# A change to a kernel

A Trainium2 kernel in raw Bass. Each change is traced through the code before it is run; then its result is given, and at the end why.

## The inputs

From the reference program:

~~~python
kernel_name = 'mk_adj_resnorm_d2_adj_r2_73db6b'
~~~

The reference program's inputs, by name, type and shape:

~~~text
x: float32 [8, 1024, 256]
adj: float32 [1024, 1024]
L0_gnn_Wq: float32 [256, 256]
L0_gnn_Wk: float32 [256, 256]
L0_gnn_Wv: float32 [256, 256]
L1_gnn_Wq: float32 [256, 256]
L1_gnn_bq: float32 [256]
L1_gnn_Wk: float32 [256, 256]
L1_gnn_bk: float32 [256]
L1_gnn_Wv: float32 [256, 256]
L1_gnn_bv: float32 [256]
L1_gnn_Wo: float32 [256, 256]
L1_gnn_bo: float32 [256]
~~~

## The kernel

This version passes the check below.

~~~python
from contextlib import ExitStack
import numpy as np
import concourse.bass as bass
from concourse import mybir
ALU = mybir.AluOpType
ACT = mybir.ActivationFunctionType
F32 = mybir.dt.float32
F32R = mybir.dt.float32r
B, N, D, H = 8, 1024, 256, 8
HD = D // H
P = 128
C = D // P
T = N // P
HALF = 512
TH = HALF // P
HPG = P // HD
HG = H // HPG
GQ = 256
QT = GQ // P
UPG = QT * HPG
GROUPS = HG * (N // GQ)
UNITS = GROUPS * UPG
MASK = 1.0e9
EPS = 1e-5
QSCALE = -1.0 / float(np.sqrt(np.float32(HD)))
RING = 6
SUMS, COLS = 6, 7
WO_BANK = (COLS, COLS, 1, SUMS)
TURN_AT = 6
PARTS = 3
NRING = 3
ADJ = 4
def job_list():
    jobs = [("xT", c, q) for q in range(2) for c in range(C)]
    jobs += [("G", 0, m) for m in range(C)]
    jobs += [("v0", p) for p in range(T // 2)]
    jobs += [("rel", 0, m) for m in range(T)]
    jobs += [("G", 1, m) for m in range(C)]
    jobs += [("out", 0, t) for t in range(TH)]
    jobs += [("rel", 1, m) for m in range(TURN_AT)]
    jobs += [("x1T", 0, c) for c in range(C)]
    jobs += [("rel", 1, m) for m in range(TURN_AT, T)]
    jobs += [("qk", 0, 0), ("qk", 0, 1)]
    jobs += [("out", 1, t) for t in range(TH)]
    jobs += [("qk", 0, 2), ("v1", 0, 0)]
    jobs += [("x1T", 1, c) for c in range(C)]
    jobs += [("v1", 0, 1)]
    jobs += [("qk", 1, 0), ("qk", 1, 1), ("v1", 1, 0), ("v1", 1, 1)]
    jobs += [("qk", 1, 2), ("qk", 0, 3), ("qk", 1, 3)]
    return jobs
JOBS = job_list()
CUT = [name for name in JOBS if name[0] not in ("out", "v1")]
INDEX = {name: i for i, name in enumerate(JOBS)}
LATE = ("qk", 1, 3)
FIRST_BANK = (5 - (len(JOBS) - 2)) % RING
def bank(name):
    return SUMS if name == LATE else (INDEX[name] + FIRST_BANK) % RING
def done(name):
    return INDEX[name] + 1
def cut_high(name):
    return CUT.index(name) + 1
def act_copies_second(u):
    g, r = divmod(u, UPG)
    return r == 3 or (g >= 6 and r == 2)
def out_bank(g):
    return SUMS if g < GROUPS - 1 else 2
def unit(u):
    g, r = divmod(u, UPG)
    hg, qp = divmod(g, N // GQ)
    qi, j = divmod(r, HPG)
    return g, hg, qp * GQ, qi, j
def build(nc, x, adj, wq0, wk0, wv0, wq1, bq1, wk1, bk1, wv1, bv1, wo1, bo1, out):
    with ExitStack() as ctx:
        def sb(name, shape, dt=F32):
            return ctx.enter_context(nc.sbuf_tensor(name, shape, dt))
        def sem(name):
            return ctx.enter_context(nc.semaphore(name))
        PS = ctx.enter_context(nc.psum_tensor("PS", [P, 8, HALF], F32))
        def overlay(size, *sets):
            found = []
            for one in sets:
                with ExitStack() as place:
                    for name, shape, dt in one:
                        found.append(place.enter_context(nc.sbuf_tensor(name, shape, dt)))
            sb(sets[0][0][0] + "_place", [P, size])
            return found
        negmask = sb("negmask", [P, T, N])
        A0 = sb("A0", [P, 2, C, D], F32R)
        wv0T = sb("wv0T", [P, 2, C, D], F32R)
        w1 = sb("w1", [P, 3, 2, C, D], F32R)
        wo = sb("wo", [P, C, D])
        bqc = sb("bqc", [P, C])
        bkc = sb("bkc", [P, C])
        bvb = sb("bvb", [P, D])
        bob = sb("bob", [P, D])
        ident = sb("ident", [P, P])
        ones = sb("ones", [P, HD])
        pick = sb("pick", [P, 1])
        mhalf = sb("mhalf", [P, T])
        minus = sb("minus", [P, T])
        eps = sb("eps", [P, T])
        xs, x1Tal = overlay(T * D, [("xs", [P, T, D], F32)], [("x1Tal", [P, C, HALF], F32R)])
        x1 = sb("x1", [P, T, D])
        qhi = QO = sb("QO", [P, HG, N])
        qlo = sb("qlo", [P, HG, N])
        k0 = sb("k0", [P, 2, N])
        QS = sb("QS", [P, 2, HPG, GQ])
        KS0 = sb("KS0", [P, HPG, N])
        vs, v0h = overlay(T * D, [("vs", [P, T, D], F32)], [("v0h", [P, T, D], F32R)])
        KS1, adjr, sq, rf = overlay(
            HPG * N,
            [("KS1", [P, HPG, N], F32)],
            [("adjr", [P, ADJ, HALF], F32),
             ("sq", [P, 2, HALF], F32),
             ("rf", [P, 2, HALF], F32)])
        pt, nr, rel, xT, v0l, k1, G, x1Ta, _, x1Tb = overlay(
            2 * HPG * T * GQ + NRING * N,
            [("pt", [P, 2, HPG, T, GQ], F32), ("nr", [P, NRING, N], F32)],
            [("rel", [P, 2, T, HALF], F32R),
             ("xT", [P, 2, C, N], F32R),
             ("v0l", [P, T, D], F32R),
             ("k1", [P, 2, N], F32),
             ("G", [P, 2, C, HALF], F32R),
             ("x1Ta", [P, C, HALF], F32R)],
            [("before_x1Tb", [P, 2 * T * HALF], F32), ("x1Tb", [P, 2, C, HALF], F32R)])
        stats = sb("stats", [P, T, 6])
        nsq = sb("nsq", [P, T])
        rnorm = sb("rnorm", [P, T])
        mv = sb("mv", [P, T, 2])
        rstd = sb("rstd", [P, T])
        shift = sb("shift", [P, T])
        least = sb("least", [P, UNITS])
        rowsum = sb("rowsum", [P, UNITS])
        rrow = sb("rrow", [P, UPG])
        v0 = (v0h, v0l)
        x1T = ((x1Ta[:], x1Tal[:]), (x1Tb[:, 0], x1Tb[:, 1]))
        sums = QO[:, HG - 1, HALF:N]
        rexp = k0[:, 0, 0:QT * P].rearrange("p (q j d) -> p q j d", q=QT, j=HPG)
        rT = k0[:, 1, 0:GQ]
        w0, w1in = [pt[:, 0, k, 0:6].rearrange("p (w c) d -> p w c d", c=C) for k in range(2)]
        passed = sem("passed")
        w0_in = sem("w0_in")
        w1_in = sem("w1_in")
        wo_in = sem("wo_in")
        mask_in = [sem(f"mask_in{k}") for k in range(2)]
        stacks_ready = sem("stacks_ready")
        consts = sem("consts")
        setup_pe = sem("setup_pe")
        setup_high = sem("setup_high")
        setup_dve = sem("setup_dve")
        w1_high = sem("w1_high")
        w1_low = sem("w1_low")
        mask_ready = sem("mask_ready")
        x_in = sem("x_in")
        adj_in = [sem(f"adj_in{k}") for k in range(ADJ)]
        bank_filled = sem("bank_filled")
        high = sem("high")
        drained = sem("drained")
        rel_cut = sem("rel_cut")
        squared = sem("squared")
        sums_added = sem("sums_added")
        sums_out = sem("sums_out")
        cols_ready = sem("cols_ready")
        nsq_ready = sem("nsq_ready")
        rnorm_ready = sem("rnorm_ready")
        stat_step = sem("stat_step")
        var_ready = sem("var_ready")
        pool_step = sem("pool_step")
        rstd_ready = sem("rstd_ready")
        x1_ready = sem("x1_ready")
        x1b_ready = sem("x1b_ready")
        q_scaled = sem("q_scaled")
        ks_in = [[sem(f"ks_in{g}{j}") for j in range(HPG)] for g in range(HG)]
        qs_in = [[sem(f"qs_in{g}{j}") for j in range(HPG)] for g in range(2)]
        scores = sem("scores")
        masked = sem("masked")
        probs = sem("probs")
        turned_a = sem("turned_a")
        turned_b = sem("turned_b")
        pt_a = sem("pt_a")
        pt_b = sem("pt_b")
        rrow_ready = sem("rrow_ready")
        rexp_ready = sem("rexp_ready")
        rT_filled = sem("rT_filled")
        rT_ready = sem("rT_ready")
        pv_done = sem("pv_done")
        o_ready = sem("o_ready")
        wo_filled = sem("wo_filled")
        wo_drained = sem("wo_drained")
        y_ready = sem("y_ready")
        out_done = sem("out_done")
        block = ctx.enter_context(nc.Block())
        xv = x.rearrange("b (t p) d -> b p t d", p=P)
        ov = out.rearrange("b (t p) d -> b p t d", p=P)
        adjv = adj.rearrange("(t p) n -> p t n", p=P)
        wview = lambda w: w.rearrange("(c p) e -> p c e", p=P)
        row = lambda v: v.rearrange("(a n) -> a n", a=1)
        K_LOADS = (32 * PARTS, 32 * HPG)
        Q_LOADS = 16 * PARTS
        def alone(eng, signal, value):
            eng.wait_ge(signal, value)
            eng.sem_inc(passed, 1)
        def load_x(sp, b):
            sp.dma_start(xs[:], xv[bass.ds(b, 1)].rearrange("o p t d -> p (o t) d")).then_inc(x_in, 16)
        def load_adj(sp, i):
            h, m = divmod(i, T)
            sp.dma_start(adjr[:, i % ADJ], adjv[:, m, h * HALF:(h + 1) * HALF]).then_inc(adj_in[i % ADJ], 16)
        def load_k(sp, hg, cols, inc):
            for j in range(HPG):
                for r in range(HPG if hg else PARTS):
                    sp.dma_start((KS1 if hg else KS0)[r * HD:(r + 1) * HD, j, cols],
                                 (k1 if hg else k0)[j * HD:(j + 1) * HD, r % 2, cols]).then_inc(ks_in[hg][j], inc)
        def load_q(sp, g):
            _, hg, q0, _, _ = unit(g * UPG)
            for j in range(HPG):
                for r, src in enumerate((qhi, qhi, qlo)):
                    sp.dma_start(QS[r * HD:(r + 1) * HD, g % 2, j, :],
                                 src[j * HD:(j + 1) * HD, hg, q0:q0 + GQ]).then_inc(qs_in[g % 2][j], 16)
        def load_first_q(sp):
            for j in range(HPG):
                for r, src in enumerate((qhi, qhi, qlo)):
                    sp.dma_start(QS[r * HD:(r + 1) * HD, :, j, :],
                                 src[j * HD:(j + 1) * HD, 0, 0:2 * GQ].rearrange("p (g q) -> p g q", g=2)) \
                      .then_inc(qs_in[0][j], 16)
        @block.sync
        def _(sp):
            for w, src in enumerate((wq0, wk0, wv0)):
                sp.dma_start(w0[:, w], wview(src)).then_inc(w0_in, 16)
            for w, src in enumerate((wq1, wk1, wv1)):
                sp.dma_start(w1in[:, w], wview(src)).then_inc(w1_in, 16)
            for dst, src in ((bqc, bq1), (bkc, bk1)):
                for c in range(C):
                    sp.dma_start(dst[:, c:c + 1], src[c * P:(c + 1) * P].rearrange("(p a) -> p a", a=1)) \
                      .then_inc(w1_in, 16)
            load_x(sp, 0)
            for k in range(2):
                tiles = slice(k * TH, (k + 1) * TH)
                sp.dma_start(negmask[:, tiles], adjv[:, tiles]).then_inc(mask_in[k], 16)
            sp.dma_start(wo[:], wview(wo1)).then_inc(wo_in, 16)
            for dst, src in ((bvb, bv1), (bob, bo1)):
                sp.dma_start(dst[:], row(src).to_broadcast([P, D])).then_inc(wo_in, 16)
            for i in range(ADJ):
                load_adj(sp, i)
            with sp.Fori(0, B) as b:
                for i in range(ADJ, 2 * T):
                    h0, m0 = divmod(i - ADJ, T)
                    sp.wait_ge(drained, 1 + b * len(JOBS) + done(("rel", h0, m0)))
                    load_adj(sp, i)
                first, second = slice(0, HALF), slice(HALF, N)
                sp.wait_ge(drained, 1 + b * len(JOBS) + done(("qk", 0, 0)))
                load_k(sp, 0, first, 16)
                sp.wait_ge(drained, 1 + b * len(JOBS) + done(("qk", 0, 1)))
                load_first_q(sp)
                sp.wait_ge(drained, 1 + b * len(JOBS) + done(("qk", 1, 0)))
                load_k(sp, 0, second, 16)
                sp.wait_ge(drained, 1 + b * len(JOBS) + done(("qk", 1, 2)))
                load_k(sp, 1, slice(0, N), 32)
                sp.wait_ge(drained, 1 + (b + 1) * len(JOBS))
                load_x(sp, (b + 1) % B)
                for g in range(2, GROUPS):
                    sp.wait_ge(scores, 1 + b * UNITS + (g - 1) * UPG)
                    load_q(sp, g)
                sp.wait_ge(scores, 1 + (b + 1) * UNITS)
                for i in range(ADJ):
                    load_adj(sp, i)
                sp.wait_ge(y_ready, (b + 1) * T)
                sp.dma_start(ov[bass.ds(b, 1)].rearrange("o p t d -> p (o t) d"), x1[:]).then_inc(out_done, 16)
            sp.wait_ge(x_in, (B + 1) * 16)
            for k in range(ADJ):
                sp.wait_ge(adj_in[k], (B * (2 * T // ADJ) + 1) * 16)
            sp.wait_ge(out_done, 16 + B * 16)
        def inverse_deviation(pool, b, k, tiles, steps):
            pool.wait_ge(var_ready, b * 4 + k + 1)
            pool.tensor_tensor(rstd[:, tiles], mv[:, tiles, 1], eps[:, tiles], ALU.add).then_inc(pool_step, 1)
            pool.wait_ge(pool_step, steps + 1)
            return pool.tensor_tensor(rstd[:, tiles], rstd[:, tiles], mhalf[:, tiles], ALU.pow)
        @block.gpsimd
        def _(pool):
            pool.memset(ident[:], 0.0).then_inc(pool_step, 1)
            pool.memset(pick[:], 0.0).then_inc(pool_step, 1)
            for dst, value in ((ones, 1.0), (mhalf, -0.5), (eps, EPS), (minus, -1.0)):
                pool.memset(dst[:], value).then_inc(consts, 1)
            pool.wait_ge(pool_step, 2)
            pool.affine_select(out=ident[:], in_=ident[:], compare_op=ALU.not_equal, fill=1.0, base=0,
                               pattern=[[-1, P]], channel_multiplier=1).then_inc(consts, 1)
            for g in range(HPG):
                pool.affine_select(out=pick[:], in_=pick[:], compare_op=ALU.not_equal, fill=1.0,
                                   base=-g * HD, pattern=[[0, 1]], channel_multiplier=1).then_inc(pool_step, 1)
                pool.wait_ge(pool_step, 3 + g)
            pool.memset(rnorm[:], 0.0).then_inc(consts, 1)
            first = 2 + HPG
            per = 7
            with pool.Fori(0, B) as b:
                for h in range(2):
                    tiles = slice(h * TH, (h + 1) * TH)
                    pool.wait_ge(nsq_ready, b * 2 + h + 1)
                    pool.tensor_tensor(rnorm[:, tiles], nsq[:, tiles], mhalf[:, tiles], ALU.pow) \
                        .then_inc(rnorm_ready, 1)
                    for k, part in enumerate((tiles,) if h == 0 else (slice(TH, T - 1), slice(T - 1, T))):
                        inverse_deviation(pool, b, h + k, part, first + b * per + h + k).then_inc(rstd_ready, 1)
                    if h == 0:
                        alone(pool, rstd_ready, b * 3 + 1)
                        for t in range(2):
                            pool.tensor_scalar(x1[:, t], x1[:, t], mv[:, t, 0:1], rstd[:, t:t + 1],
                                               ALU.subtract, ALU.mult).then_inc(x1_ready, 1)
                pool.wait_ge(wo_in, 16 * 3)
                for h in range(2):
                    for t in range(h * TH, (h + 1) * TH):
                        if t == h * TH:
                            pool.wait_ge(bank_filled, b * len(JOBS) + done(("x1T", h, C - 1)))
                        pool.tensor_tensor(x1[:, t], x1[:, t], bob[:], ALU.add).then_inc(x1b_ready, 1)
                for g in range(GROUPS):
                    pool.wait_ge(probs, b * UNITS + (g + 1) * UPG)
                    pool.tensor_tensor(rrow[:], rowsum[:, g * UPG:(g + 1) * UPG], minus[:], ALU.pow) \
                        .then_inc(rrow_ready, 1)
                    alone(pool, rT_filled, 1 + b * GROUPS + g)
                    alone(pool, rrow_ready, b * GROUPS + g + 1)
                    pool.tensor_copy(rexp, rrow[:].rearrange("p (q j a) -> p q j a", q=QT, a=1)
                                     .to_broadcast([P, QT, HPG, HD])).then_inc(rexp_ready, 1)
                steps = first + b * per + 3
                inverse_deviation(pool, b, 3, slice(0, T), steps).then_inc(pool_step, 1)
                pool.wait_ge(pool_step, steps + 2)
                pool.tensor_tensor(shift[:], mv[:, :, 0], rstd[:], ALU.mult).then_inc(pool_step, 1)
                pool.wait_ge(pool_step, steps + 3)
                pool.tensor_tensor(shift[:], shift[:], minus[:], ALU.mult).then_inc(pool_step, 1)
                alone(pool, pool_step, steps + 4)
                for t in range(T):
                    pool.tensor_scalar(x1[:, t], x1[:, t], rstd[:, t:t + 1], shift[:, t:t + 1],
                                       ALU.mult, ALU.add).then_inc(y_ready, 1)
        @block.tensor
        def _(pe):
            mm = nc.tensor.matmul
            for s in (pv_done, scores, rT_filled):
                pe.sem_inc(s, 1)
            def wait_drained(b, name):
                pe.wait_ge(drained, 1 + b * len(JOBS) + done(name))
            def start_job(b, name):
                i = INDEX[name]
                if i >= RING and name != LATE:
                    wait_drained(b, JOBS[i - RING])
                return PS[:, bank(name)]
            def three_passes(to, stationary, moving, first, final):
                for n, (r, k) in enumerate(((0, 0), (0, 1), (1, 0))):
                    last = mm(to, stationary(r), moving(k), start=first and n == 0, stop=final and n == 2)
                return last
            pe.wait_ge(consts, 6)
            pe.wait_ge(w0_in, 16 * 3)
            for m in range(C):
                for c in range(C):
                    mm(PS[:, m, 0:D], w0[:, 0, c, m * P:(m + 1) * P], w0[:, 1, c, :],
                       start=(c == 0), stop=(c == C - 1)).then_inc(setup_pe, 1)
                    nc.tensor.transpose(PS[:, 2 + m, c * P:(c + 1) * P], w0[:, 2, c, m * P:(m + 1) * P],
                                        ident[:]).then_inc(setup_pe, 1)
            pe.wait_ge(setup_dve, 2 * C)
            with pe.Fori(0, B) as b:
                pe.wait_ge(x_in, b * 16 + 16)
                for q in range(2):
                    for c in range(C):
                        to = start_job(b, ("xT", c, q))
                        for i in range(TH):
                            last = nc.tensor.transpose(to[:, i * P:(i + 1) * P],
                                                       xs[:, q * TH + i, c * P:(c + 1) * P], ident[:])
                        last.then_inc(bank_filled, 1)
                def project_g(h):
                    cols = slice(h * HALF, (h + 1) * HALF)
                    to = [start_job(b, ("G", h, m)) for m in range(C)]
                    for k in range(2):
                        if h == 0 and k == 1:
                            wait_drained(b, ("xT", C - 1, 0))
                        for m in range(C):
                            for c in range(C):
                                for r in range(2 - k):
                                    last = mm(to[m], A0[:, r, c, m * P:(m + 1) * P], xT[:, k, c, cols],
                                              start=(k == c == r == 0), stop=(k == 1 and c == C - 1))
                            if k == 1:
                                last.then_inc(bank_filled, 1)
                pe.wait_ge(high, b * len(CUT) + cut_high(("xT", C - 1, 0)))
                pe.wait_ge(wo_drained, 1 + b * (T // 2))
                project_g(0)
                wait_drained(b, ("xT", C - 1, 1))
                for p in range(T // 2):
                    to = start_job(b, ("v0", p))
                    for i in range(2):
                        for c in range(C):
                            t = 2 * p + i
                            last = three_passes(to[:, i * D:(i + 1) * D],
                                                lambda r: xT[:, r, c, t * P:(t + 1) * P],
                                                lambda k: wv0T[:, k, c, :], c == 0, c == C - 1)
                    last.then_inc(bank_filled, 1)
                def add_squares(h, m):
                    pe.wait_ge(squared, b * 2 * T + h * T + m + 1)
                    g = m % 4
                    mm(PS[g * HD:(g + 1) * HD, SUMS], ones[:], sq[:, m % 2],
                       start=(m < 4), stop=(m >= 4)).then_inc(sums_added, 1)
                def rel_tiles(h, tiles):
                    if tiles[0] == 0:
                        wait_drained(b, ("G", h, C - 1))
                    for m in tiles:
                        to = start_job(b, ("rel", h, m))
                        for c in range(C):
                            last = three_passes(to, lambda r: xT[:, r, c, m * P:(m + 1) * P],
                                                lambda k: G[:, k, c, :], c == 0, c == C - 1)
                        last.then_inc(bank_filled, 1)
                        if m >= 2:
                            add_squares(h, m - 2)
                def norm_columns(h):
                    pe.wait_ge(sums_out, b * 2 + h + 1)
                    for t in range(TH):
                        last = mm(PS[:, COLS, t:t + 1], sums[:, t * P:(t + 1) * P], pick[:],
                                  start=True, stop=True)
                    last.then_inc(cols_ready, 1)
                def out_tiles(h):
                    pe.wait_ge(rel_cut, b * 2 * T + (h + 1) * T)
                    for t in range(TH):
                        to = start_job(b, ("out", h, t))
                        for m in range(T):
                            last = three_passes(to[:, 0:D], lambda r: rel[:, r, m, t * P:(t + 1) * P],
                                                lambda k: v0[k][:, m, :], m == 0, m == T - 1)
                        last.then_inc(bank_filled, 1)
                        if t == 0:
                            norm_columns(h)
                def turn_x1(h):
                    pe.wait_ge(x1_ready, 1 + b * T + (h + 1) * TH)
                    for c in range(C):
                        to = start_job(b, ("x1T", h, c))
                        for i in range(TH):
                            last = nc.tensor.transpose(to[:, i * P:(i + 1) * P],
                                                       x1[:, h * TH + i, c * P:(c + 1) * P], ident[:])
                        last.then_inc(bank_filled, 1)
                def project_qk(h, parts):
                    for w in parts:
                        hg, q = divmod(w, 2)
                        to = start_job(b, ("qk", h, w))
                        for k in range(2):
                            if w == 0:
                                if k:
                                    wait_drained(b, ("x1T", h, C - 1))
                                else:
                                    pe.wait_ge(high, b * len(CUT) + cut_high(("x1T", h, C - 1)))
                            for c in range(C):
                                for r in range(2 - k):
                                    last = mm(to, w1[:, 0 if q else 1, r, c, hg * P:(hg + 1) * P],
                                              x1T[h][k][:, c, :], start=(k == c == r == 0),
                                              stop=(k == 1 and c == C - 1))
                        last.then_inc(bank_filled, 1)
                def values(h, pairs):
                    for p in pairs:
                        to = start_job(b, ("v1", h, p))
                        for i in range(2):
                            t = 2 * p + i
                            for c in range(C):
                                last = three_passes(to[:, i * D:(i + 1) * D],
                                                    lambda r: x1T[h][r][:, c, t * P:(t + 1) * P],
                                                    lambda k: w1[:, 2, k, c, :], c == 0, c == C - 1)
                        last.then_inc(bank_filled, 1)
                rel_tiles(0, range(T))
                project_g(1)
                add_squares(0, T - 2)
                add_squares(0, T - 1)
                wait_drained(b, ("v0", T // 2 - 1))
                out_tiles(0)
                rel_tiles(1, range(TURN_AT))
                turn_x1(0)
                rel_tiles(1, range(TURN_AT, T))
                pe.wait_ge(w1_high, 3)
                pe.wait_ge(w1_low, 3)
                project_qk(0, (0, 1))
                add_squares(1, T - 2)
                add_squares(1, T - 1)
                out_tiles(1)
                project_qk(0, (2,))
                values(0, (0,))
                turn_x1(1)
                values(0, (1,))
                project_qk(1, (0, 1))
                values(1, (0, 1))
                project_qk(1, (2,))
                project_qk(0, (3,))
                def score(u):
                    g, hg, q0, qi, j = unit(u)
                    if u >= 2:
                        pe.wait_ge(masked, b * UNITS + u - 1)
                    if qi == 0 and g % 2 == 0:
                        pe.wait_ge(qs_in[0][j], (b * (GROUPS // 2) + g // 2 + 1) * Q_LOADS)
                    if qi == 0 and g % 2 == 1 and g > 1:
                        pe.wait_ge(qs_in[1][j], (b * (GROUPS // 2 - 1) + g // 2) * Q_LOADS)
                    if qi == 0 and q0 == 0:
                        pe.wait_ge(ks_in[hg][j], (b + 1) * K_LOADS[hg])
                    for h in range(2):
                        last = mm(PS[:, 2 * (u % 2) + h], QS[:, g % 2, j, qi * P:(qi + 1) * P].bitcast(F32R),
                                  (KS1 if hg else KS0)[:, j, h * HALF:(h + 1) * HALF].bitcast(F32R),
                                  start=True, stop=True)
                    last.then_inc(scores, 1)
                def turn(u):
                    pe.wait_ge(probs, b * UNITS + u + 1)
                    for k, (free, done) in enumerate(((pt_a, turned_a), (pt_b, turned_b))):
                        pe.wait_ge(free, 1 + b * UNITS + u)
                        for i in range(TH):
                            t = k * TH + i
                            last = nc.tensor.transpose(PS[:, 4 + k, i * P:(i + 1) * P],
                                                       nr[:, u % NRING, t * P:(t + 1) * P], ident[:])
                        last.then_inc(done, 1)
                def outputs(g, t):
                    hg = unit(g * UPG)[1]
                    if t == 0:
                        pe.wait_ge(pt_a, 1 + b * UNITS + (g + 1) * UPG)
                        pe.wait_ge(pt_b, 1 + b * UNITS + (g + 1) * UPG)
                        if g < GROUPS - 1:
                            pe.wait_ge(o_ready, 1 + b * GROUPS + g)
                    for j in range(HPG):
                        h = hg * HPG + j
                        last = mm(PS[j * HD:(j + 1) * HD, out_bank(g), 0:GQ], vs[:, t, h * HD:(h + 1) * HD],
                                  pt[:, g % 2, j, t, :], start=(t == 0), stop=(t == T - 1))
                    if t == T - 1:
                        last.then_inc(pv_done, 1)
                def turn_rowsums(g):
                    pe.wait_ge(rexp_ready, b * GROUPS + g + 1)
                    pe.wait_ge(rT_ready, 1 + b * GROUPS + g)
                    for qi in range(QT):
                        last = nc.tensor.transpose(PS[:, COLS, qi * P:(qi + 1) * P],
                                                   rexp[:, qi].rearrange("p j d -> p (j d)"), ident[:])
                    last.then_inc(rT_filled, 1)
                def project_out(p):
                    if p == 0:
                        pe.wait_ge(wo_in, 16 * 3)
                    pe.wait_ge(o_ready, 1 + b * GROUPS + GROUPS // 2 + p + 1)
                    for i in range(2):
                        t = 2 * p + i
                        for c in range(C):
                            last = mm(PS[:, WO_BANK[p], i * D:(i + 1) * D], QO[:, c, t * P:(t + 1) * P],
                                      wo[:, c, :], start=(c == 0), stop=(c == C - 1))
                    last.then_inc(wo_filled, 1)
                pe.wait_ge(stacks_ready, 2)
                wait_drained(b, ("qk", 1, 1))
                score(0)
                wait_drained(b, ("v1", 1, 1))
                score(1)
                project_qk(1, (3,))
                wait_drained(b, ("qk", 0, 3))
                for u in range(UNITS):
                    g, r = divmod(u, UPG)
                    if u + 2 < UNITS:
                        score(u + 2)
                    if g >= 6 and r == 1:
                        project_out(g - 6)
                    turn(u)
                    if g >= 1:
                        if r == 4:
                            if g >= 6:
                                pe.wait_ge(wo_drained, 1 + b * (T // 2) + g - 5)
                            turn_rowsums(g - 1)
                        outputs(g - 1, r)
                for t in range(T):
                    if t == TH:
                        pe.wait_ge(wo_drained, 1 + b * (T // 2) + 2)
                        turn_rowsums(GROUPS - 1)
                    outputs(GROUPS - 1, t)
                project_out(2)
                project_out(3)
        @block.scalar
        def _(act):
            for s in (pt_a, rT_ready):
                act.sem_inc(s, 1)
            act.wait_ge(setup_pe, 2 * C * C)
            for m in range(C):
                act.activation(A0[:, 0, m, :], PS[:, m, 0:D], ACT.Copy).then_inc(setup_high, 1)
                act.activation(wv0T[:, 0, m, :], PS[:, 2 + m, 0:D], ACT.Copy).then_inc(setup_high, 1)
            act.wait_ge(w1_in, 16 * (3 + 2 * C))
            act.wait_ge(q_scaled, 2)
            for w in range(3):
                act.activation(w1[:, w, 0], w1in[:, w], ACT.Copy).then_inc(w1_high, 1)
            with act.Fori(0, B) as b:
                def fill_wait(name):
                    act.wait_ge(bank_filled, b * len(JOBS) + done(name))
                    return PS[:, bank(name)]
                def high_half(dst, name):
                    act.activation(dst, fill_wait(name), ACT.Copy).then_inc(high, 1)
                for q in range(2):
                    for c in range(C):
                        high_half(xT[:, 0, c, q * HALF:(q + 1) * HALF], ("xT", c, q))
                for m in range(C):
                    high_half(G[:, 0, m, :], ("G", 0, m))
                for p in range(T // 2):
                    high_half(v0h[:, 2 * p:2 * p + 2, :].rearrange("p t d -> p (t d)"), ("v0", p))
                def rel_high(h, tiles):
                    for m in tiles:
                        i = h * T + m
                        act.wait_ge(drained, 1 + b * len(JOBS) + done(("rel", h, m)))
                        act.activation(rel[:, 0, m, :], rf[:, i % 2], ACT.Copy).then_inc(high, 1)
                        if i >= 2:
                            act.wait_ge(sums_added, b * 2 * T + i - 1)
                        act.activation(sq[:, i % 2], rf[:, i % 2], ACT.Square).then_inc(squared, 1)
                def move_sums(h):
                    act.wait_ge(sums_added, b * 2 * T + (h + 1) * T)
                    if h:
                        act.wait_ge(cols_ready, b * 2 + h)
                    act.activation(sums, PS[:, SUMS], ACT.Copy).then_inc(sums_out, 1)
                def high_x1T(h):
                    for c in range(C):
                        high_half(x1T[h][0][:, c, :], ("x1T", h, c))
                def high_qk(h, parts):
                    for w in parts:
                        hg, q = divmod(w, 2)
                        dst = qhi[:, hg] if q else (k1 if hg else k0)[:, 0]
                        act.activation(dst[:, h * HALF:(h + 1) * HALF].bitcast(F32R), fill_wait(("qk", h, w)),
                                       ACT.Identity, bias=(bqc if q else bkc)[:, hg:hg + 1]).then_inc(high, 1)
                rel_high(0, range(T))
                for m in range(C):
                    high_half(G[:, 0, m, :], ("G", 1, m))
                move_sums(0)
                rel_high(1, range(TURN_AT))
                high_x1T(0)
                rel_high(1, range(TURN_AT, T))
                high_qk(0, (0,))
                move_sums(1)
                high_qk(0, (1,))
                high_qk(0, (2,))
                high_x1T(1)
                high_qk(1, (0, 1, 2))
                high_qk(0, (3,))
                def exps(u):
                    act.wait_ge(masked, b * UNITS + u + 1)
                    act.activation(nr[:, u % NRING], nr[:, u % NRING], ACT.Exp, bias=least[:, u:u + 1],
                                   scale=-1.0, accum_out=rowsum[:, u:u + 1]).then_inc(probs, 1)
                def rowsums_out(g):
                    act.wait_ge(rT_filled, 1 + b * GROUPS + g + 1)
                    act.wait_ge(o_ready, 1 + b * GROUPS + g)
                    act.activation(rT, PS[:, COLS, 0:GQ], ACT.Copy).then_inc(rT_ready, 1)
                exps(0)
                high_qk(1, (3,))
                exps(1)
                for u in range(UNITS):
                    g, r = divmod(u, UPG)
                    _, _, _, qi, j = unit(u)
                    if u == UPG + HPG - 1:
                        for head in range(HPG):
                            act.wait_ge(ks_in[1][head], (b + 1) * K_LOADS[1])
                    if r == 0 and g >= 2:
                        act.wait_ge(pv_done, 1 + b * GROUPS + g - 1)
                    act.wait_ge(turned_a, b * UNITS + u + 1)
                    act.activation(pt[:, g % 2, j, 0:TH, qi * P:(qi + 1) * P],
                                   PS[:, 4].rearrange("p (t q) -> p t q", q=P), ACT.Copy).then_inc(pt_a, 1)
                    if act_copies_second(u):
                        act.wait_ge(turned_b, b * UNITS + u + 1)
                        act.activation(pt[:, g % 2, j, TH:T, qi * P:(qi + 1) * P],
                                       PS[:, 5].rearrange("p (t q) -> p t q", q=P), ACT.Copy).then_inc(pt_b, 1)
                    if u + 2 < UNITS:
                        exps(u + 2)
                    if g >= 1 and r == 6:
                        rowsums_out(g - 1)
                rowsums_out(GROUPS - 1)
        @block.vector
        def _(dve):
            v = nc.vector
            for s in (drained, pt_b, o_ready, x1_ready, wo_drained):
                dve.sem_inc(s, 1)
            dve.sem_inc(out_done, 16)
            dve.wait_ge(w1_in, 16 * (3 + 2 * C))
            for what in (w1in[:, 0], bqc[:]):
                v.tensor_scalar(what, what, QSCALE, None, ALU.mult).then_inc(q_scaled, 1)
            v.memset(QS[PARTS * HD:P], 0.0).then_inc(stacks_ready, 1)
            v.memset(KS0[PARTS * HD:P], 0.0).then_inc(stacks_ready, 1)
            dve.wait_ge(setup_high, 2 * C)
            for m in range(C):
                v.tensor_tensor(A0[:, 1, m, :], PS[:, m, 0:D], A0[:, 0, m, :].bitcast(F32),
                                ALU.subtract).then_inc(setup_dve, 1)
                v.tensor_tensor(wv0T[:, 1, m, :], PS[:, 2 + m, 0:D], wv0T[:, 0, m, :].bitcast(F32),
                                ALU.subtract).then_inc(setup_dve, 1)
            dve.wait_ge(w1_high, 3)
            for w in range(3):
                v.tensor_tensor(w1[:, w, 1], w1in[:, w], w1[:, w, 0].bitcast(F32), ALU.subtract) \
                    .then_inc(w1_low, 1)
            for k in range(2):
                dve.wait_ge(mask_in[k], 16)
                tiles = slice(k * TH, (k + 1) * TH)
                v.tensor_scalar(negmask[:, tiles], negmask[:, tiles], 1.0, -MASK, ALU.subtract, ALU.mult) \
                    .then_inc(mask_ready, 1)
            dve.wait_ge(mask_ready, 2)
            with dve.Fori(0, B) as b:
                def fill_wait(name):
                    dve.wait_ge(bank_filled, b * len(JOBS) + done(name))
                    return PS[:, bank(name)]
                def low_half(dst, hi, name):
                    dve.wait_ge(high, b * len(CUT) + cut_high(name))
                    v.tensor_tensor(dst, PS[:, bank(name)], hi.bitcast(F32), ALU.subtract) \
                        .then_inc(drained, 1)
                for q in range(2):
                    for c in range(C):
                        cols = slice(q * HALF, (q + 1) * HALF)
                        low_half(xT[:, 1, c, cols], xT[:, 0, c, cols], ("xT", c, q))
                for m in range(C):
                    low_half(G[:, 1, m, :], G[:, 0, m, :], ("G", 0, m))
                for p in range(T // 2):
                    pair = [w[:, 2 * p:2 * p + 2, :].rearrange("p t d -> p (t d)") for w in v0]
                    low_half(pair[1], pair[0], ("v0", p))
                def low_x1T(h):
                    for c in range(C):
                        low_half(x1T[h][1][:, c, :], x1T[h][0][:, c, :], ("x1T", h, c))
                def mask_rel(h):
                    def cut_rel(m):
                        i = h * T + m
                        dve.wait_ge(high, b * len(CUT) + cut_high(("rel", h, m)))
                        v.tensor_tensor(rel[:, 1, m, :], rf[:, i % 2], rel[:, 0, m, :].bitcast(F32),
                                        ALU.subtract).then_inc(rel_cut, 1)
                    for m in range(T):
                        i = h * T + m
                        dve.wait_ge(adj_in[i % ADJ], (b * (2 * T // ADJ) + i // ADJ + 1) * 16)
                        if i >= 2:
                            dve.wait_ge(squared, b * 2 * T + i - 1)
                            dve.wait_ge(rel_cut, b * 2 * T + i - 1)
                        v.tensor_tensor(rf[:, i % 2], fill_wait(("rel", h, m)), adjr[:, i % ADJ], ALU.mult) \
                            .then_inc(drained, 1)
                        if m >= 1 and not (h == 1 and m == TURN_AT):
                            cut_rel(m - 1)
                        if h == 1 and m in (2, 3):
                            normalise([m])
                        if h == 1 and m == TURN_AT - 1:
                            cut_rel(m)
                            low_x1T(0)
                    cut_rel(T - 1)
                def norm_out(h):
                    dve.wait_ge(cols_ready, b * 2 + h + 1)
                    v.tensor_copy(nsq[:, h * TH:(h + 1) * TH], PS[:, COLS, 0:TH]).then_inc(nsq_ready, 1)
                def residual(h):
                    dve.wait_ge(rnorm_ready, b * 2 + h + 1)
                    if h == 0:
                        dve.wait_ge(out_done, 16 + b * 16)
                    for i in range(TH):
                        t = h * TH + i
                        v.scalar_tensor_tensor(out=x1[:, t], in0=fill_wait(("out", h, i))[:, 0:D],
                                               scalar=rnorm[:, t:t + 1], in1=xs[:, t], op0=ALU.mult,
                                               op1=ALU.add).then_inc(drained, 1)
                        dve.wait_ge(drained, 1 + b * len(JOBS) + done(("out", h, i)))
                        v.bn_stats(stats[:, t], x1[:, t]).then_inc(stat_step, 1)
                        if i == TH - 1 or (h == 1 and i == TH - 2):
                            alone(dve, stat_step, b * 2 * T + t + 1)
                            for n in range(h * TH, t + 1) if h == 0 or i < TH - 1 else (t,):
                                last = v.bn_aggr(mv[:, n], stats[:, n])
                            last.then_inc(var_ready, 1)
                        if h == 1 and i == TH - 2:
                            normalise(range(TH, T - 1))
                def normalise(tiles):
                    dve.wait_ge(rstd_ready, b * 3 + (0, 1, 2)[(tiles[0] >= TH) + (tiles[0] == T - 1)] + 1)
                    for t in tiles:
                        v.tensor_scalar(x1[:, t], x1[:, t], mv[:, t, 0:1], rstd[:, t:t + 1],
                                        ALU.subtract, ALU.mult).then_inc(x1_ready, 1)
                def cut(h, parts):
                    for w in parts:
                        hg, q = divmod(w, 2)
                        cols = slice(h * HALF, (h + 1) * HALF)
                        kh = (k1 if hg else k0)
                        hi, lo = (qhi[:, hg], qlo[:, hg]) if q else (kh[:, 0], kh[:, 1])
                        dve.wait_ge(high, b * len(CUT) + cut_high(("qk", h, w)))
                        v.scalar_tensor_tensor(out=lo[:, cols].bitcast(F32R), in0=PS[:, bank(("qk", h, w))],
                                               scalar=(bqc if q else bkc)[:, hg:hg + 1], in1=hi[:, cols],
                                               op0=ALU.add, op1=ALU.subtract).then_inc(drained, 1)
                def add_bv(h, pairs):
                    if h == 0 and pairs[0] == 0:
                        dve.wait_ge(wo_in, 16 * 3)
                    for p in pairs:
                        t = h * TH + 2 * p
                        src = fill_wait(("v1", h, p)).rearrange("p (t d) -> p t d", d=D)
                        v.tensor_tensor(vs[:, t:t + 2, :], src, bvb[:].rearrange("p (a d) -> p a d", a=1)
                                        .to_broadcast([P, 2, D]), ALU.add).then_inc(drained, 1)
                mask_rel(0)
                for m in range(C):
                    low_half(G[:, 1, m, :], G[:, 0, m, :], ("G", 1, m))
                norm_out(0)
                residual(0)
                mask_rel(1)
                cut(0, (0, 1))
                norm_out(1)
                residual(1)
                normalise([T - 1])
                cut(0, (2,))
                add_bv(0, (0,))
                low_x1T(1)
                add_bv(0, (1,))
                cut(1, (0, 1))
                add_bv(1, (0, 1))
                def mask_scores(u):
                    _, _, q0, qi, _ = unit(u)
                    if u >= NRING:
                        dve.wait_ge(turned_b, b * UNITS + u - NRING + 1)
                    alone(dve, scores, 1 + b * UNITS + u + 1)
                    k = 2 * (u % 2)
                    v.tensor_tensor_reduce(out=nr[:, u % NRING], in0=PS[:, k:k + 2].rearrange("p k n -> p (k n)"),
                                           in1=negmask[:, q0 // P + qi], scale=1.0, scalar=3.0e38,
                                           op0=ALU.add, op1=ALU.min,
                                           accum_out=least[:, u:u + 1]).then_inc(masked, 1)
                def group_out(g):
                    _, hg, q0, _, _ = unit(g * UPG)
                    dve.wait_ge(pv_done, 1 + b * GROUPS + g + 1)
                    dve.wait_ge(rT_ready, 1 + b * GROUPS + g + 1)
                    v.tensor_tensor(QO[:, hg, q0:q0 + GQ], PS[:, out_bank(g), 0:GQ], rT, ALU.mult) \
                        .then_inc(o_ready, 1)
                def residual_out(p):
                    if p == 0:
                        dve.wait_ge(x1b_ready, (b + 1) * T)
                    dve.wait_ge(wo_filled, b * (T // 2) + p + 1)
                    dst = x1[:, 2 * p:2 * p + 2, :].rearrange("p t d -> p (t d)")
                    v.tensor_tensor(dst, PS[:, WO_BANK[p]], dst, ALU.add).then_inc(wo_drained, 1)
                def residual_stats(p, i):
                    dve.wait_ge(wo_drained, 1 + b * (T // 2) + p + 1)
                    v.bn_stats(stats[:, 2 * p + i], x1[:, 2 * p + i]).then_inc(stat_step, 1)
                cut(1, (2,))
                mask_scores(0)
                cut(0, (3,))
                mask_scores(1)
                for u in range(UNITS):
                    g, r = divmod(u, UPG)
                    _, _, _, qi, j = unit(u)
                    if r == 0 and g >= 2:
                        group_out(g - 2)
                    if u + 2 < UNITS:
                        mask_scores(u + 2)
                    if u == 2 * UPG - 1:
                        for head in range(HPG):
                            dve.wait_ge(ks_in[1][head], (b + 1) * K_LOADS[1])
                    if not act_copies_second(u):
                        dve.wait_ge(turned_b, b * UNITS + u + 1)
                        v.tensor_copy(pt[:, g % 2, j, TH:T, qi * P:(qi + 1) * P],
                                      PS[:, 5].rearrange("p (t q) -> p t q", q=P)).then_inc(pt_b, 1)
                    if u == 0:
                        cut(1, (3,))
                    if g >= 6 and r == 2:
                        residual_out(g - 6)
                    if g >= 6 and r in (4, 5):
                        residual_stats(g - 6, r - 4)
                group_out(GROUPS - 2)
                group_out(GROUPS - 1)
                for p in (2, 3):
                    residual_out(p)
                    for i in range(2):
                        residual_stats(p, i)
                    alone(dve, stat_step, b * 2 * T + T + 2 * p + 2)
                    for t in range(T - 2) if p == 2 else (T - 2, T - 1):
                        last = v.bn_aggr(mv[:, t], stats[:, t])
                last.then_inc(var_ready, 1)
_INS = ["x", "adj", "L0_gnn_Wq", "L0_gnn_Wk", "L0_gnn_Wv", "L1_gnn_Wq", "L1_gnn_bq", "L1_gnn_Wk", "L1_gnn_bk",
        "L1_gnn_Wv", "L1_gnn_bv", "L1_gnn_Wo", "L1_gnn_bo"]
def kernel(**inputs):
    import concourse.bacc as bacc
    from concourse.bass_utils import run_bass_kernel_spmd
    nc = bacc.Bacc("TRN2", target_bir_lowering=False, num_devices=1, dynamic_dma_scratch_size=2048)
    arrays, args = {}, []
    for name in _INS:
        a = np.ascontiguousarray(inputs[name])
        arrays[f"in_{name}"] = a
        args.append(nc.dram_tensor(f"in_{name}", a.shape, mybir.dt.from_np(a.dtype), kind="ExternalInput").ap())
    out = nc.dram_tensor("out_0", (B, N, D), F32, kind="ExternalOutput").ap()
    build(nc, *args, out)
    r = run_bass_kernel_spmd(nc, [arrays], core_ids=[0])
    return r.results[0]["out_0"]
~~~

## The check

Each version is built for the chip and then run in the instruction-level simulator with its race detector on. The run must end, and the outputs must be finite and agree with the reference within bounds. A version can fail by a data race, a semaphore race, a deadlock, NaN or inf, wrong values, a read of memory that it has not written, or a refusal by the build. The simulator fills memory that was never written with NaN and refuses most reads of bytes that still belong to an earlier tile. The race detector takes semaphore waits and drains, with what follows from them, as order. Queue order serves between TensorE's matmuls and transposes, except in the row-tile case below; on another engine it does not order a compute instruction's write after an earlier compute instruction's read, whatever the distance. It also counts as data races, when nothing orders them, two engines on one PSUM bank and 32-partition quadrant, reads included; two matmuls from different row tiles of one tiling mode into one bank and quadrant; and two Pool instructions in which different Q7 cores both read or both write the same 16 partitions, the cores being counted from each operand's start partition. A wait on an engine's compute instruction covers its earlier compute instructions. Most reads of SBUF or PSUM bytes last written under another tensor's name are refused, padding included.

## Change 1, to the kernel above

~~~diff
--- before.py
+++ after.py
@@ -61,7 +61,7 @@
     return CUT.index(name) + 1
 def act_copies_second(u):
     g, r = divmod(u, UPG)
-    return r == 3 or (g >= 6 and r == 2)
+    return r == 3 or (g == 6 and r == 2)
 def out_bank(g):
     return SUMS if g < GROUPS - 1 else 2
 def unit(u):
@@ -541,15 +541,17 @@
                     g, r = divmod(u, UPG)
                     if u + 2 < UNITS:
                         score(u + 2)
-                    if g >= 6 and r == 1:
-                        project_out(g - 6)
+                    if g == 6 and r == 1:
+                        project_out(0)
                     turn(u)
                     if g >= 1:
                         if r == 4:
-                            if g >= 6:
-                                pe.wait_ge(wo_drained, 1 + b * (T // 2) + g - 5)
+                            if g == 6:
+                                pe.wait_ge(wo_drained, 1 + b * (T // 2) + 1)
                             turn_rowsums(g - 1)
                         outputs(g - 1, r)
+                pe.wait_ge(rT_ready, b * GROUPS + GROUPS)
+                project_out(1)
                 for t in range(T):
                     if t == TH:
                         pe.wait_ge(wo_drained, 1 + b * (T // 2) + 2)
@@ -737,8 +739,6 @@
                             for n in range(h * TH, t + 1) if h == 0 or i < TH - 1 else (t,):
                                 last = v.bn_aggr(mv[:, n], stats[:, n])
                             last.then_inc(var_ready, 1)
-                        if h == 1 and i == TH - 2:
-                            normalise(range(TH, T - 1))
                 def normalise(tiles):
                     dve.wait_ge(rstd_ready, b * 3 + (0, 1, 2)[(tiles[0] >= TH) + (tiles[0] == T - 1)] + 1)
                     for t in tiles:
@@ -771,6 +771,7 @@
                 cut(0, (0, 1))
                 norm_out(1)
                 residual(1)
+                normalise(range(TH, T - 1))
                 normalise([T - 1])
                 cut(0, (2,))
                 add_bv(0, (0,))
@@ -823,11 +824,14 @@
                                       PS[:, 5].rearrange("p (t q) -> p t q", q=P)).then_inc(pt_b, 1)
                     if u == 0:
                         cut(1, (3,))
-                    if g >= 6 and r == 2:
-                        residual_out(g - 6)
-                    if g >= 6 and r in (4, 5):
-                        residual_stats(g - 6, r - 4)
+                    if g == 6 and r == 2:
+                        residual_out(0)
+                    if g == 6 and r in (4, 5):
+                        residual_stats(0, r - 4)
                 group_out(GROUPS - 2)
+                residual_out(1)
+                for i in range(2):
+                    residual_stats(1, i)
                 group_out(GROUPS - 1)
                 for p in (2, 3):
                     residual_out(p)
~~~

### Trace

1. The hunks in order.
   - `act_copies_second`: unit u=58 (g=7, r=2) moves its bank 5 copy from ScalarE to VectorE. It touches `pt`, `pt_b` and `turned_b`.
   - PE: `project_out(1)` leaves g=7, r=1 and goes after the unit loop, behind `pe.wait_ge(rT_ready, b * GROUPS + GROUPS)`. The `wo_drained` wait before `turn_rowsums(6)` is dropped. Bank 7 is involved.
   - `residual(1)`: the `normalise(range(TH, T - 1))` call is removed from the i=2 trip.
   - The same call is added after `residual(1)`. It touches `x1`, `mv`, `rstd` and `x1_ready`.
   - VectorE: `residual_out(1)` and `residual_stats(1, i)` move between `group_out(6)` and `group_out(7)`.

2. Constants: T=8, TH=4, UPG=8, GROUPS=8, UNITS=64, HPG=4, `WO_BANK = (7, 7, 1, 6)`. The job list has 52 entries, so FIRST_BANK is (5-50)%6 = 3.

3. Unit 58. Both engines consult the same function, so exactly one copies each unit. VectorE now runs `dve.wait_ge(turned_b, b * UNITS + u + 1)`, i.e. 64b+59, then copies PS[:, 5] and increments `pt_b`. Could two engines' increments of `pt_b` satisfy one wait in either order? `turn(59)` waits `pt_b` at 1+64b+59 before it refills bank 5, and the copy of unit 59 needs the `turned_b` that follows. Increments therefore come one at a time in unit order. Bank 5 thus has one reader between fills. The destination `pt[:, 1, ...]` was last read by `outputs(5, ...)`; VectorE passed `group_out(5)` at u=56, which waits `pv_done` 1+8b+6. Units 50 (g=6, r=2) and 59 (r=3) stay on ScalarE. This closes.

4. The score ring with unit 58 on VectorE: `mask_scores(60)` comes first and needs `turned_b` 64b+58, i.e. `turn(57)`. PE in trip 58 issues `score(60)` before `turn(58)`, with `masked` 64b+59, already given by `mask_scores(58)`. No loop is formed.

5. Bank 7 at g=6: `project_out(0)` at r=1, `residual_out(0)` on VectorE at r=2, then PE waits `wo_drained` 1+4b+1 before `turn_rowsums(5)`. The old expression g-5 gave 1 too, so nothing shifts.

6. Bank 7 at g=7. The dropped wait was for `residual_out(1)`, whose matmul has not yet been issued. Is `turn_rowsums(6)` still clear of earlier readers? The readers are `residual_out(0)`, already waited for at g=6, and ScalarE's `rowsums_out(5)`. The latter raises `rT_ready` to 1+8b+6, and `turn_rowsums(6)` waits exactly 1 + 8b + 6. It closes.

7. The new `project_out(1)`. `rT_ready` starts at 1 and `rowsums_out(g)` brings it to 1+8b+g+1. The wait 8b+8 therefore means `rowsums_out(6)`, the reader of bank 7 just before. For b=0 that is 8, for b=7 it is 64; an off-by-one does not appear. The operand wait is `o_ready` >= 1+8b+4+1+1, meaning `group_out(5)`, which wrote QO hg=1, columns 256 to 511. The matmul reads tokens t=2,3, those same columns, and hg=0 is older. VectorE's concurrent `group_out(6)` writes columns 512 to 767. No byte is shared.

8. Progress of that wait. ScalarE reaches `rowsums_out(6)` at u=62 and needs `rT_filled` 1+8b+7, issued by PE at u=60, and `o_ready` 1+8b+6, from VectorE at u=56. None of these depends on PE beyond the loop. It closes.

9. After the loop, by engine. PE: `project_out(1)`, `outputs(7, 0..3)`, wait `wo_drained` 1+4b+2, `turn_rowsums(7)`. VectorE: `group_out(6)` needs `pv_done` 1+8b+7 (`outputs(6, 7)` at u=63) and `rT_ready` 8b+8; then `residual_out(1)` waits `wo_filled` 4b+2. That comes from `project_out(1)`, ahead of the PE wait. PE then goes on, Pool's `rexp_ready` 8b+8 needs only `probs` and `rT_filled` 1+8b+7, and `rowsums_out(7)` needs `o_ready` 1+8b+7 from `group_out(6)`, which VectorE did first. `group_out(7)` follows. Could `outputs(7, ...)` wait on VectorE? Its first trip waits only on `pt_a` and `pt_b` because g=7 skips `o_ready`. No cycle exists.

10. Bank 7 at the end: VectorE's read by `residual_out(1)` is ordered before `turn_rowsums(7)` by the `wo_drained` wait at t=4. `outputs(7, ...)` uses bank 2, whose last score reader was `mask_scores(63)`, covered by `turn(63)` waiting `probs`. `outputs(6, ...)` is in bank 6, read only by `group_out(6)`; `project_out(3)` waits for `group_out(7)` before writing it. The Trainium skill asks for guarding by bank and quadrant, and each pair has its wait.

11. Counts. `wo_filled` and `wo_drained` still go 1,2,3,4 per batch in PE and VectorE order. `stat_step` per batch is 8 from `residual` plus two per p; before the p=2 aggregation it is 16b+14, matching T+2p+2=14. `residual_stats(1, i)` waits `wo_drained` 1+4b+2. `x1b_ready` was awaited in full at p=0, so Pool's bias add on x1 tiles 2 and 3 is finished. The next batch's `project_g(0)` waits 1+4(b+1), covering all four.

12. The moved normalise. Does anything in trip i=3 need it? PE's job banks wait `drained` only, and Pool's second deviation waits `var_ready` 4b+3, from `bn_aggr(mv[:, 7])`. Pool's earlier one waits 4b+2, so `rstd_ready` 3b+2 arrives regardless. `turn_x1(1)` waits `x1_ready` 1+8b+8, and VectorE issues all its increments before needing PE's result. No stall.

13. Overlaps from that move: Pool may write `rstd[:, 7]` while VectorE reads `rstd[:, 4:7]`, and VectorE may write `mv[:, 7]` (elements 14, 15) while Pool reads elements 9, 11, 13. The bytes are disjoint. Is the in-place write of x1[:, 4..6] ordered after `bn_stats` read it? `alone(dve, stat_step, ...)` at t=6 covers those reads. The write also sits behind `rstd_ready` 3b+2, whose chain passes through `bn_aggr`. `normalise` is defined before the new call.

14. Forecast: the riskiest new access is `project_out(1)` overwriting bank 7 after `rowsums_out(6)`; `pe.wait_ge(rT_ready, b * GROUPS + GROUPS)` closes it, and the wait at t == TH closes the other side. No fault was found on any path, so a pass is expected.

Verdict before the run: it passes the check (chance of passing: 94 in 100).

### Result

The version passed the check.

## Why change 1 passed

A near version failed with a data race:

~~~text
PsumBankConflict: PSUM bank conflict (core 0): PE WRITE(PS) and the earlier Activation READ(PS) both use PSUM bank 7, partitions 0-31, and nothing orders them: the earlier instruction is Activation instruction #208 and engine PE is only synchronized with Activation instructions through #207.
Prior Instruction I-3465 : ACT Activation wait:S[o_ready]>=R[Activation_tmp_3409] out=[dt.float32@k0_set+1024:[[2048, 128], [1, 256]]] in=[dt.float32@PS_set+3584:[[4096, 128], [1, 256]], 0, 1, 0] func=ActivationFunctionType.Copy  update:S[rT_ready]++1
[cut]
~~~

From that version to this one:

~~~diff
--- before.py
+++ after.py
@@ -551,4 +551,5 @@
                             turn_rowsums(g - 1)
                         outputs(g - 1, r)
+                pe.wait_ge(rT_ready, b * GROUPS + GROUPS)
                 project_out(1)
                 for t in range(T):
~~~

The place where this could most easily have broken is bank 7, which `project_out(1)` shares with `turn_rowsums(6)` through `WO_BANK = (COLS, COLS, 1, SUMS)`. ScalarE's `rowsums_out(6)` reads that bank.

`pe.wait_ge(rT_ready, b * GROUPS + GROUPS)` keeps it right. `rT_ready` starts at 1 and `rowsums_out(6)` brings it to 8b+8, exactly the awaited value.

The near version lacks only this line. PE's latest ScalarE wait was then `turn(63)` on `pt_a` at 1+64b+63, which covers the copy of unit 62. `rowsums_out(6)` is the next ScalarE instruction, matching "#208" against "through #207". In the first batch the count agrees: 65 instructions outside the attention units (the last of them, `high_qk(1, (3,))`, comes after `exps(0)`), 64 exponentials, 63 first copies, 9 second copies and 7 row-sum reads make 208. The reader's `rT_ready` update and offset 3584 = 7 × 512 also fit. The message does not name the PE write; it is likely the first matmul of `project_out(1)`.

On the other side, `pe.wait_ge(wo_drained, 1 + b * (T // 2) + 2)` puts `residual_out(1)` before `turn_rowsums(7)`.

The deciding rule, that two engines may not use one PSUM bank and quadrant unordered, stands in the message and in the Trainium skill's PSUM page. The chip itself was not run.

The trace in hindsight. The forecast was right. Step 7 decided it: the wait value 8b+8 is `rowsums_out(6)`, recounted as 1+8b+6+1. Steps 6 and 10 close the earlier and later uses of bank 7.

Step 9 is false in "needs only `probs` and `rT_filled` 1+8b+7": Pool also runs `alone(pool, rrow_ready, b * GROUPS + g + 1)`, which is 8b+8 for g=7. Pool's own preceding instruction meets it, so no cycle follows.

The pass settles the simulator's view of the moved `normalise` and of unit 58's copy on VectorE. The near run shows that neither `o_ready` nor `turn(63)` orders the bank 7 read.

To carry over. When a matmul is moved past another user of its PSUM bank, find that bank's last reader on each engine and check that a wait reaches that very read; a wait on the same engine's preceding instruction does not cover it.
